# A change to a kernel

A Trainium2 kernel in raw Bass. Each change is traced through the code before it is run; then its result is given, and at the end why.

## The inputs

The reference program's inputs, by name, type and shape:

~~~text
x: float32 [12500, 128]
src: int32 [400000]
dst: int32 [400000]
edge_attr_64: float32 [400000, 64]
L0_gnn_node_W1: float32 [128, 64]
L0_gnn_node_b1: float32 [64]
L0_gnn_node_W2: float32 [64, 64]
L0_gnn_node_b2: float32 [64]
L0_gnn_edge_W1: float32 [64, 64]
L0_gnn_edge_b1: float32 [64]
L0_gnn_edge_W2: float32 [64, 64]
L0_gnn_edge_b2: float32 [64]
L0_gnn_msg_W1: float32 [192, 64]
L0_gnn_msg_b1: float32 [64]
L0_gnn_msg_W2: float32 [64, 64]
L0_gnn_msg_b2: float32 [64]
L0_gnn_upd_W1: float32 [192, 64]
L0_gnn_upd_b1: float32 [64]
L0_gnn_upd_W2: float32 [64, 128]
L0_gnn_upd_b2: float32 [128]
L0_gnn_ln_g: float32 [128]
L0_gnn_ln_b: float32 [128]
~~~

## The kernel

This version passes the check below. Parts that the changes do not touch are left out, as marked.

~~~python
import numpy as np
import concourse.bass as bass
import concourse.mybir as mybir
from contextlib import ExitStack
F32, I32 = mybir.dt.float32, mybir.dt.int32
ALU, ACT, AX = mybir.AluOpType, mybir.ActivationFunctionType, mybir.AxisListType
ds = bass.ds
P = 128
H = 64
D = 128
W = 64
TILES = 5
UE = TILES * P
HALF = UE // 2
ROUND = 25
CHUNKS = [5, 4, 4, 4, 4, 4]
SLOT_AT = [0, 5]
RING = 5
HOTS = 3
BRING = 9
BLAG = BRING - 1
LEAD = 5
GN = 500
GJ = 4
# ... lines 25 to 30 stand in the diff
def build(nc, a, out):
    with ExitStack() as stack:
        program(nc, a, out, stack)
def program(nc, a, out, stack):
    def sb(name, shape, dt):
        return stack.enter_context(nc.sbuf_tensor(name, shape, dt))
    def ps(name, shape, dt=F32):
        return stack.enter_context(nc.psum_tensor(name, shape, dt))
    def sem(name):
        return stack.enter_context(nc.semaphore(name))
    N = a["x"].shape[0]
    E = a["edgeT"].shape[1]
    UNITS = E // UE
    GROUPS = N // GN
    ROUNDS = UNITS // ROUND
    WINDOWS = -(-N // W)
    NPAD = N + W
    assert UNITS * UE == E and ROUNDS * ROUND == UNITS and GROUPS * GN == N and ROUNDS == GROUPS
    assert sum(CHUNKS) == ROUND and LEAD + max(AT.values()) < ROUND
    PAIRS = -(-N // (2 * NB))
    whole = N // (2 * NB)
    left = N - whole * 2 * NB
    assert PAIRS == whole + 1 and 0 < left <= NB and left % GJ == 0
    pair_of = [(k * 2 * NB, 2, NB) for k in range(whole)] + [(whole * 2 * NB, 1, left)]
    a_table = nc.dram_tensor("a_table", (NPAD, H), F32, kind="Internal").ap()
# ... lines 56 to 64 stand in the diff
    w_e1 = sb("w_e1", [P, P], F32)
    b_e1 = sb("b_e1", [P, 1], F32)
    w_n1 = sb("w_n1", [D, H], F32)
    b_n1 = sb("b_n1", [P, 1], F32)
    n2T = sb("n2T", [H, H], F32)
    e2T = sb("e2T", [H, H], F32)
    m2T = sb("m2T", [H, H], F32)
    wm1 = sb("wm1", [H, 3, H], F32)
    u1g = sb("u1g", [H, H], F32)
    vecs = sb("vecs", [H, 3], F32)
    b_m1 = sb("b_m1", [1, H], F32)
    ones = sb("ones", [P, P], F32)
    w_ab = sb("w_ab", [P, 2 * H], F32)
    b_ab = sb("b_ab", [P, 2, H], F32)
    w_ux = sb("w_ux", [D, H], F32)
    w_ug = sb("w_ug", [H + 1, H], F32)
    b_u1 = sb("b_u1", [H, 1], F32)
    w_u2 = sb("w_u2", [H + 1, D], F32)
# ... lines 83 to 94 stand in the diff
    SR = 3
    xT = [work[:, k * 2 * NB:(k + 1) * 2 * NB] for k in range(XR)]
# ... lines 97 to 105 stand in the diff
    dst_raw = sb("dst_raw", [P, TILES], I32)
    src_raw = sb("src_raw", [P, TILES], I32)
    dst_f = sb("dst_f", [P, TILES], F32)
    a_rows = sb("a_rows", [P, TILES, H], F32)
    iota_k = sb("iota_k", [P, W], F32)
    def piece_of_work(k, rows, shape=None):
        t = work[0:rows, k * BANK:(k + 1) * BANK]
# ... lines 113 to 123 stand in the diff
    rstd = sb("rstd", [GP, GJ], F32)
    var = sb("var", [GP, GJ], F32)
    half = sb("half", [GP, GJ], F32)
    bits = sb("bits", [GP, GJ], I32)
    p_hid = ps("p_hid", [P, 2, BANK])
# ... lines 129 to 135 stand in the diff
    p_w, p_a, p_u, p_flag = p_last[:, 0:2 * H], p_last[:, 2 * H:3 * H], p_last[0:H + 1, 3 * H:5 * H], p_last[0:1, 400:401]
    spans = [(k, min(BANK, UNITS - k), bank) for k, bank in zip(range(0, UNITS, BANK), (p_const, p_last))]
    assert spans[-1][0] + spans[-1][1] == UNITS
    CUT = BANK // 4
    pieces = [(k + at, min(CUT, c - at), at, bank) for k, c, bank in spans for at in range(0, c, CUT)]
    ends = sb("ends", [P, 2, len(pieces)], F32)
    s_wx = sem("x_layer_in")
    s_bx = sem("x_bias_in")
    s_wf = sem("first_fold_in")
    s_w = sem("weights_in")
    s_bias = sem("biases_in")
    s_dst = sem("dst_in")
    s_src = sem("src_in")
    s_x = [sem(f"x_in{i}") for i in range(XR)]
    s_const = sem("constants")
    s_pool = sem("pool_constants")
    s_fold = sem("folded")
    s_fcopy = sem("folded_copied")
    s_h = sem("hidden_psum")
    s_n1 = sem("hidden_done")
    s_ab = sem("ab_psum")
    s_abc = sem("ab_copied")
    s_sta = [sem(f"a_stored{i}") for i in range(SR)]
    s_stb = [sem(f"b_stored{i}") for i in range(SR)]
    s_pad = sem("pad_stored")
    s_sf = sem("start_float")
    s_ends = sem("piece_ends")
    s_local = sem("local_dst")
    s_sp = sem("start_spread")
    s_v = sem("vector_chain")
    s_bad = sem("bad_sum")
    s_flag = sem("flag_done")
    e_in = [sem(f"e_in{i}") for i in range(2)]
# ... lines 169 to 179 stand in the diff
    marks = {str(e.engine): sem(f"mark{n}") for n, e in enumerate((nc.sync, nc.gpsimd, nc.tensor, nc.scalar, nc.vector))}
    gen = {n: sem("gen_" + n) for n in ("in", "b", "hid_mm", "hid", "pre_mm", "pre", "msg", "hot", "sum", "done", "v")}
    bias_loads = [(vecs[:, 0:1], a["node_b2"].unsqueeze(1)), (vecs[:, 1:2], a["edge_b2"].unsqueeze(1)),
                  (b_m1[:, :], a["msg_b1"].unsqueeze(0))]
# ... lines 184 to 189 stand in the diff
        (w_e1[0:H, 0:H], a["edge_W1"]), (w_e1[H:P, H:P], a["edge_W1"]),
        (b_e1[0:H, :], a["edge_b1"].unsqueeze(1)), (b_e1[H:P, :], a["edge_b1"].unsqueeze(1)),
        (w_ux[:, :], a["upd_W1"][0:D, :]), (b_u1[:, :], a["upd_b1"].unsqueeze(1)),
        (w_u2[0:H, :], a["upd_W2"]), (w_u2[H:H + 1, :], a["upd_b2"].unsqueeze(0)),
        (ln_g[:, :], a["ln_g"].partition_broadcast(P)), (ln_b[:, :], a["ln_b"].partition_broadcast(P)),
    ]
    s_w2 = sem("later_weights_in")
    s_ux = sem("up_x_in")
    s_um = sem("up_mean")
    s_uu = sem("up_hidden_psum")
    s_uh = sem("up_hidden")
    s_ud = sem("up_psum")
    s_uv = sem("up_vector_chain")
    s_uo = sem("up_result")
    s_out = sem("out_stored")
    def stores(k, which):
        return len([n for n in range(k) if n % SR == which])
    def table_rows(table, k):
        first, gs, n = pair_of[k]
        return table[first:first + gs * n, :].rearrange("(g p j) n -> p g (j n)", g=gs, j=GJ)
    def staged(k, which):
        _, gs, n = pair_of[k]
        return to_ab[0:n // GJ, k % SR, which, 0:gs * GJ, :].rearrange("p (g j) n -> p g (j n)", j=GJ)
    def sync_nodes(eng):
        LAG = 3
        eng.dma_start(w_n1[:, :], a["node_W1"]).then_inc(s_wx, 16)
        for k in range(PAIRS + LAG):
            if k < PAIRS:
                first, gs, n = pair_of[k]
                if k >= XR:
                    eng.wait_ge(s_h, k - XR + 1)
                eng.dma_start(xT[k % XR][:, 0:gs * n], a["xT"][:, first:first + gs * n]).then_inc(s_x[k % XR], 16)
            if k == 0:
                for rows in (slice(0, H), slice(H, P)):
                    eng.dma_start(b_n1[rows, :], a["node_b1"].unsqueeze(1)).then_inc(s_bx, 16)
            if k == 1:
                for to, of in bias_loads:
                    eng.dma_start(to, of).then_inc(s_bias, 16)
            if k == 4:
                eng.dma_start(src[:, 0:FIRST], a["src"][:, 0:FIRST]).then_inc(s_src, 16)
# ... lines 230 to 233 left out
        eng.dma_start(src[:, FIRST:], a["src"][:, FIRST:]).then_inc(s_src, 16)
    def a_table_stored(eng):
        for i in range(SR):
            eng.wait_ge(s_sta[i], 16 * stores(PAIRS, i))
        eng.wait_ge(s_pad, 16)
    def pool_nodes(eng):
        eng.iota(iota[:, :], [[1, W]], base=0, channel_multiplier=0,
                 allow_small_or_imprecise_dtypes=True).then_inc(s_pool, 1)
        eng.iota(iota_p[:, :], [[0, 1]], base=-H, channel_multiplier=1,
                 allow_small_or_imprecise_dtypes=True).then_inc(s_pool, 1)
        eng.memset(pad[:, :], 0.0).then_inc(s_pool, 1)
        eng.iota(must[:, ROUND + LEAD:], [[GN, ROUNDS - 1], [0, ROUND]], base=GN, channel_multiplier=0,
                 allow_small_or_imprecise_dtypes=True).then_inc(s_pool, 1)
        eng.memset(agg[:, :], 0.0).then_inc(s_pool, 1)
        eng.wait_ge(s_pool, 3)
        eng.dma_start(a_table[N:NPAD, :], pad[:, :]).then_inc(s_pad, 16)
        for k in range(PAIRS):
            eng.wait_ge(s_abc, k + 1)
            eng.dma_start(table_rows(a_table, k), staged(k, 0)).then_inc(s_sta[k % SR], 16)
        for i in range(SR):
            eng.wait_ge(s_stb[i], 16 * stores(PAIRS, i))
    def scalar_nodes(eng):
        for to, of in first_fold:
            eng.dma_start(to, of).then_inc(s_wf, 16)
        eng.wait_ge(s_bx, 32)
        for k in range(PAIRS):
            if k < PAIRS:
                _, gs, n = pair_of[k]
                eng.wait_ge(s_h, k + 1)
                if k >= SR:
                    eng.wait_ge(s_ab, k - SR + 1)
# ... lines 265 to 270 stand in the diff
            if k == 5:
                eng.dma_start(dst[:, :], a["dst"]).then_inc(s_dst, 16)
        for to, of in later_loads:
            eng.dma_start(to, of).then_inc(s_w2, 16)
    def tensor_nodes(eng):
        mm = eng.matmul
        def node_hidden(k):
# ... lines 278 to 284 stand in the diff
            last.then_inc(s_h, 1)
        def node_tables(k):
            _, gs, n = pair_of[k]
            eng.wait_ge(s_n1, k + 1)
            if k >= 2:
                eng.wait_ge(s_abc, k - 1)
            rows = n // GJ
            for j in range(GJ):
                for g in range(gs):
                    last = mm(p_ab[k % 2][0:rows, g, j * 2 * H:(j + 1) * 2 * H],
                              n1[k % SR][g * H:(g + 1) * H, j * rows:(j + 1) * rows], w_ab[g * H:(g + 1) * H, :],
                              start=True, stop=True)
            last.then_inc(s_ab, 1)
        eng.wait_ge(s_wx, 16)
        node_hidden(0)
# ... lines 300 to 304 left out
        for k, part in enumerate((0, 0, 1)):
            mm(p_a, vecs[:, part:part + 1].to_broadcast([H, P]), wm1[:, k, :], start=k == 0, stop=False)
# ... lines 307 to 309 left out
        for k in range(PAIRS):
            if 0 < k < PAIRS - 1:
# ... lines 312 to 318 left out
            if k == STARTS_AT:
                eng.wait_ge(s_sf, 1)
                eng.wait_ge(s_fcopy, 4)
                for at, c, bank in spans:
                    last = mm(bank[:, 0:c], ones[0:1, :], startf[:, at:at + c], start=True, stop=True)
                last.then_inc(s_sp, 1)
        eng.wait_ge(s_v, 8)
        mm(p_flag, bad[:, 2:3], ones[:, 0:1], start=True, stop=True).then_inc(s_bad, 1)
        eng.wait_ge(s_abc, PAIRS)
# ... lines 328 to 330 left out
    def vector_nodes(eng):
        eng.memset(ones[:, :], 1.0).then_inc(s_const, 1)
        eng.memset(must[:, 0:ROUND + LEAD], 0.0)
        eng.memset(b_ab[:, 1, :], 0.0)
        eng.memset(w_e1[0:H, H:P], 0.0)
        eng.memset(w_e1[H:P, 0:H], 0.0).then_inc(s_const, 1)
        eng.memset(msg[:, :, :, H:2 * H], 1.0).then_inc(s_const, 1)
        eng.wait_ge(s_fold, 1)
        eng.tensor_copy(w_ab[:, :], p_w).then_inc(s_fcopy, 1)
        eng.tensor_copy(b_ab[:, 0, :], p_a).then_inc(s_fcopy, 1)
        def late_fold():
            eng.wait_ge(s_fold, 2)
            eng.tensor_copy(w_ug[:, :], p_u[:, 0:H]).then_inc(s_fcopy, 1)
            eng.tensor_copy(wa_ring[0:H, :, :], p_u[0:H, H:2 * H].unsqueeze(1).to_broadcast([H, RING, H])).then_inc(s_fcopy, 1)
        def window_starts():
            eng.wait_ge(s_dst, 16)
            first = dst[0:1, :].rearrange("p (u t) -> p u t", t=TILES)[:, :, 0]
            eng.tensor_copy(win_start[:, :], first).then_inc(s_v, 1)
            eng.tensor_copy(startf[:, :], first).then_inc(s_sf, 1)
# ... lines 350 to 359 stand in the diff
            at0, c, at, bank = pieces[piece]
            def step():
                def view(t):
                    return t.rearrange("p (u t) -> p u t", t=TILES)
                eng.wait_ge(s_v, 1)
                eng.wait_ge(s_sf, 1)
                eng.tensor_tensor(view(local(at0 * TILES, (at0 + c) * TILES)), view(dst[:, at0 * TILES:(at0 + c) * TILES]),
                                  bank[:, at:at + c].unsqueeze(2).to_broadcast([P, c, TILES]),
                                  ALU.subtract).then_inc(s_local, 1)
            return step
        def schedule():
            eng.wait_ge(s_pool, 4)
            eng.wait_ge(s_v, 3)
            eng.tensor_tensor(ahead[:, :], startf[:, :], must[:, 0:UNITS], ALU.subtract).then_inc(s_v, 1)
            eng.wait_ge(s_v, 4)
            eng.tensor_reduce(behind[:, 0:1], ahead[:, :], AX.X, ALU.min).then_inc(s_v, 1)
            eng.wait_ge(s_v, 5)
            eng.tensor_scalar(behind[:, 1:2], behind[:, 0:1], 0.0, None, ALU.is_lt).then_inc(s_v, 1)
        def marks_of_bad():
            eng.wait_ge(s_v, 6)
            eng.tensor_scalar(bad[:, 0:1], spread[:, 0:1], float(W), None, ALU.is_ge)
            eng.tensor_scalar(bad[:, 1:2], spread[:, 1:2], 0.0, None, ALU.is_lt).then_inc(s_v, 1)
            eng.wait_ge(s_v, 7)
            eng.tensor_tensor(bad[:, 2:3], bad[:, 0:1], bad[:, 1:2], ALU.add).then_inc(s_v, 1)
        def piece_end(which, op, piece):
            at0, c, _, _ = pieces[piece]
            def step():
                eng.wait_ge(s_local, piece + 1)
                eng.tensor_reduce(ends[:, which, piece:piece + 1], local(at0 * TILES, (at0 + c) * TILES), AX.X, op)\
# ... lines 389 to 394 left out
        steps = [local_dst(n) for n in range(len(pieces))]
        steps += [piece_end(0, ALU.max, n) for n in range(len(pieces))]
        steps += [piece_end(1, ALU.min, n) for n in range(len(pieces))]
        beside = {5: [late_fold], STARTS_AT - 1: [window_starts], STARTS_AT: [window_spread], STARTS_AT + 1: steps[0:2]}
        for k in range(PAIRS):
            _, gs, n = pair_of[k]
# ... lines 401 to 407 left out
            rows, parts = n // GJ, gs * GJ
            eng.tensor_tensor(to_ab[0:rows, s, :, 0:parts, :].rearrange("p t q n -> p q t n"),
                              p_ab[k % 2][0:rows, 0:gs, :].rearrange("p g (j t n) -> p (g j) t n", j=GJ, t=2),
                              b_ab[0:rows, :, :].unsqueeze(1).to_broadcast([rows, parts, 2, H]), ALU.add).then_inc(s_abc, 1)
            for step in beside.get(k, []):
                step()
        for step in steps[2:] + [both_ends, schedule, marks_of_bad, constants]:
            step()
        eng.memset(u_hid[H:H + 1, :], 1.0)
        eng.wait_ge(s_bad, 1)
        eng.tensor_copy(flags[:, 0:1], p_flag)
        eng.tensor_tensor(flags[:, 1:2], p_flag, behind[:, 1:2], ALU.add).then_inc(s_flag, 1)
    def wait_alone(eng, s, value):
        eng.wait_ge(s, value)
        eng.sem_inc(marks[str(eng.engine)], 1)
    def chunk_of(i):
        c = next(c for c in range(len(CHUNKS)) if i < sum(CHUNKS[:c + 1]))
        return c, i - sum(CHUNKS[:c])
    def spot(i):
        c, at = chunk_of(i)
        return SLOT_AT[c % 2] + at
    def chunk_value(r, c, each):
# ... lines 430 to 458 stand in the diff
                for at in sorted(steps):
# ... lines 460 to 485 stand in the diff
            if at == 0:
# ... lines 487 to 510 stand in the diff
    def hidden_mm(eng, r, i):
        c, at = chunk_of(i)
        if at == 0:
            wait_alone(eng, e_in[c % 2], chunk_value(r, c, 32))
        eng.matmul(p_hid[:, i % 2, 0:HALF], w_e1[:, :], e_ring[:, spot(i), :], start=True, stop=True)\
           .then_inc(hid_mm, 1)
    def tensor_round(eng, r, g, steps):
        hidden_mm(eng, r, 0)
        hidden_mm(eng, r, 1)
        for i in range(ROUND):
            done = r * ROUND + i + 1
            wait_alone(eng, a_in[i % RING], a_value(r, i))
            wait_alone(eng, hot_ok, done)
# ... lines 524 to 537 stand in the diff
        def front(i):
            eng.wait_ge(hid_mm, r * ROUND + i + 1)
            scalar_hidden(eng, i, i % 2).then_inc(hid_ok, 1)
        front(0)
# ... lines 542 to 549 stand in the diff
        def front(i):
            c, at = chunk_of(i)
            u = r * ROUND + i
            eng.tensor_tensor(hot_ring[:, i % HOTS, :, :],
                              dst[:, ds(u * TILES, TILES)].bitcast(F32).unsqueeze(2).to_broadcast([P, TILES, W]),
# ... lines 555 to 561 stand in the diff
            start = eng.value_load(win_start[0:1, ds(u, 1)], min_val=0, max_val=N - 1)
            eng.wait_ge(sum_mm, u + 1)
            window = agg[:, ds(start, W)]
            wait_alone(eng, sum_ok, u + 1)
# ... lines 566 to 576 stand in the diff
                steps[i](eng, g, r * ROUND + i + 1)
        add_sums(ROUND - 1)
    def nothing(eng):
        pass
    def up_load(eng, g, u):
        eng.dma_start(u_xT[:, :], a["xT"][:, ds(g * GN, GN)]).then_inc(s_ux, 16)
        eng.dma_start(u_x[:, :, :], a["x"][ds(g * GN, GN), :].rearrange("(p j) n -> p j n", j=GJ)).then_inc(s_ux, 16)
    def up_store(eng, g, u):
        wait_alone(eng, s_uo, g + 1)
        eng.dma_start(out[ds(g * GN, GN), :].rearrange("(p j) n -> p j n", j=GJ), o[:, :, :]).then_inc(s_out, 16)
    def up_stored(eng, g, u):
        wait_alone(eng, s_out, g * 16 + 16)
    def up_layer1(eng, g, u):
        wait_alone(eng, s_ux, g * 32 + 32)
        wait_alone(eng, s_um, g + 1)
        eng.matmul(p_up, w_ux[:, :], u_xT[:, :], start=True, stop=False)
        eng.matmul(p_up, w_ug[:, :], mean[:, :], start=False, stop=True).then_inc(s_uu, 1)
    def up_layer2(eng, g, u):
        wait_alone(eng, s_uh, g + 1)
        for j in range(GJ):
            last = eng.matmul(p_down[:, j * D:(j + 1) * D], u_hid[:, j:GN:GJ], w_u2[:, :], start=True, stop=True)
        last.then_inc(s_ud, 1)
    def up_hidden(eng, g, u):
        wait_alone(eng, s_uu, g + 1)
        eng.activation(u_hid[0:H, :], p_up, ACT.Silu, bias=b_u1[:, :]).then_inc(s_uh, 1)
    NEWTON = 3
    ROOT_GUESS = 0x5F3759DF
    MOMENTS = 5 + 3 * NEWTON
    LINKS = 7 + 2 * MOMENTS
    def link(eng, g, k, ins):
        ins.then_inc(s_uv, 1)
        wait_alone(eng, s_uv, g * LINKS + k)
    def up_mean(eng, g, u):
# ... lines 610 to 619 stand in the diff
        link(eng, g, k, last)
        for j in range(GJ):
            last = eng.bn_aggr(mv[:, j, :], stats[:, j, :])
        link(eng, g, k + 1, last)
        link(eng, g, k + 2, eng.tensor_scalar(var[:, :], mv[:, :, 1], EPS, None, ALU.add))
        link(eng, g, k + 3, eng.tensor_scalar(bits[:, :], var[:, :].bitcast(I32), 1, None, ALU.logical_shift_right))
        link(eng, g, k + 4, eng.tensor_scalar(rstd[:, :].bitcast(I32), bits[:, :], -1, ROOT_GUESS, ALU.mult, ALU.add))
        for n in range(NEWTON):
            m = k + 5 + 3 * n
            link(eng, g, m, eng.tensor_tensor(half[:, :], rstd[:, :], rstd[:, :], ALU.mult))
            link(eng, g, m + 1, eng.scalar_tensor_tensor(half[:, :], half[:, :], -0.5, var[:, :], ALU.mult, ALU.mult))
            link(eng, g, m + 2, eng.scalar_tensor_tensor(rstd[:, :], half[:, :], 1.5, rstd[:, :], ALU.add, ALU.mult))
    def normed(eng, to):
        for j in range(GJ):
            last = eng.tensor_scalar(to[:, j, :], y[:, j, :], mv[:, j, 0:1], rstd[:, j:j + 1], ALU.subtract, ALU.mult)
        return last
    def wide(t):
        return t[0:GP, :].unsqueeze(1).to_broadcast([GP, GJ, D])
    def up_sum(eng, g, u):
        wait_alone(eng, s_ud, g + 1)
        link(eng, g, 3, eng.tensor_tensor(y[:, :, :], p_down.rearrange("p (j n) -> p j n", n=D), u_x[:, :, :], ALU.add))
        moments(eng, g, 4)
    def up_norm1(eng, g, u):
        link(eng, g, 4 + MOMENTS, normed(eng, z))
    def up_affine(eng, g, u):
        link(eng, g, 5 + MOMENTS, eng.tensor_tensor(z[:, :, :], z[:, :, :], wide(ln_g), ALU.mult))
        link(eng, g, 6 + MOMENTS, eng.tensor_tensor(z[:, :, :], z[:, :, :], wide(ln_b), ALU.add))
    def up_sum2(eng, g, u):
        link(eng, g, 7 + MOMENTS, eng.tensor_tensor(y[:, :, :], z[:, :, :], u_x[:, :, :], ALU.add))
        moments(eng, g, 8 + MOMENTS)
    def up_norm2(eng, g, u):
        normed(eng, o).then_inc(s_uo, 1)
    sync_updates = {AT["load"]: up_load, AT["store"]: up_store, AT["stored"]: up_stored}
    tensor_updates = {AT["up"]: up_layer1, AT["down"]: up_layer2}
    scalar_updates = {AT["hidden"]: up_hidden}
    vector_updates = {AT["mean"]: up_mean, AT["sum"]: up_sum, AT["norm1"]: up_norm1, AT["affine"]: up_affine,
                      AT["sum2"]: up_sum2, AT["norm2"]: up_norm2}
    def sync_general(eng):
        with eng.Fori(0, UNITS) as u:
            wait_alone(eng, gen["done"], u + 1)
            for part in range(2):
                eng.dma_start(e_ring[part * H:(part + 1) * H, 0, :], a["edgeT"][:, ds(u * UE + part * HALF, HALF)])\
                   .then_inc(gen["in"], 16)
            eng.dma_start(src_raw[:, :], a["src"][:, ds(u * TILES, TILES)]).then_inc(gen["in"], 16)
            eng.dma_start(dst_raw[:, :], a["dst"][:, ds(u * TILES, TILES)]).then_inc(gen["in"], 16)
# ... lines 665 to 671 stand in the diff
                eng.indirect_dma_start(b_ring[:, 0, k, :], None, b_table,
                                       bass.IndirectOffsetOnAxis(ap=src_raw[:, k:k + 1], axis=0))\
                   .then_inc(gen["b"], 16)
                eng.indirect_dma_start(a_rows[:, k, :], None, a_table,
                                       bass.IndirectOffsetOnAxis(ap=dst_raw[:, k:k + 1], axis=0))\
                   .then_inc(gen["b"], 16)
    def tensor_general(eng):
        with eng.Fori(0, UNITS) as u:
            wait_alone(eng, gen["in"], 64 * u + 64)
            eng.matmul(p_hid[:, 0, 0:HALF], w_e1[:, :], e_ring[:, 0, :], start=True, stop=True).then_inc(gen["hid_mm"], 1)
            wait_alone(eng, gen["hid"], u + 1)
            for k in range(TILES):
                last = eng.matmul(p_pre[:, 0, k * H:(k + 1) * H], comb[0:H, 0, k * P:(k + 1) * P], wa_ring[0:H, 0, :],
                                  start=True, stop=True)
            last.then_inc(gen["pre_mm"], 1)
            wait_alone(eng, gen["msg"], u + 1)
            with eng.Fori(0, WINDOWS) as k:
                wait_alone(eng, gen["hot"], u * WINDOWS + k + 1)
                window_sums(eng, 0).then_inc(gen["sum"], 1)
    def scalar_general(eng):
        with eng.Fori(0, UNITS) as u:
# ... lines 693 to 707 stand in the diff
            with eng.Fori(0, WINDOWS) as k:
                here = links + 3 + 2 * k
                eng.tensor_scalar(iota_k[:, :], iota_k[:, :], float(W), None, ALU.add).then_inc(gen["v"], 1)
                wait_alone(eng, gen["v"], here + 1)
                eng.tensor_tensor(hot_ring[:, 0, :, :], dst_f[:, :].unsqueeze(2).to_broadcast([P, TILES, W]),
                                  iota_k[:, :].unsqueeze(1).to_broadcast([P, TILES, W]), ALU.is_equal)\
                   .then_inc(gen["hot"], 1)
                wait_alone(eng, gen["sum"], u * WINDOWS + k + 1)
                window = agg[:, ds(k * W, W)]
                eng.tensor_tensor(window, window, p_sum[:, 0, 0:W], ALU.add).then_inc(gen["v"], 1)
                wait_alone(eng, gen["v"], here + 2)
            eng.sem_inc(gen["done"], 1)
    with nc.Block() as block:
# ... lines 721 to 727 stand in the diff
            pool_nodes(eng)
            eng.wait_ge(s_src, 16)
            pool_gathers(eng, range(EARLY))
            eng.wait_ge(s_src, 32)
            eng.wait_ge(s_flag, 1)
            outside = eng.value_load(flags[0:1, 0:1], min_val=0, max_val=2 * P)
            with eng.If(outside == 0):
                pool_gathers(eng, range(EARLY, UNITS))
            with eng.Else():
                pool_general(eng)
# ... lines 738 to 744 stand in the diff
        @block.scalar
# ... lines 746 to 759 stand in the diff
            "upd_W1", "upd_b1", "upd_W2", "upd_b2", "ln_g", "ln_b"]
    d = {k: g[k] for k in keep}
    d["xT"] = g["x"].T
    d["edgeT"] = g["edge_attr_64"].T
    for k in ("node_W2", "edge_W2", "msg_W2"):
        d[k + "T"] = g[k].T
# ... lines 766 to 771 stand in the diff
    from concourse.bass_utils import run_bass_kernel_spmd
    nc = bacc.Bacc("TRN2", target_bir_lowering=False, num_devices=1)
    arrays = {f"in_{k}": t for k, t in _laid_out(inputs).items()}
    aps = {k[3:]: nc.dram_tensor(k, t.shape, mybir.dt.from_np(t.dtype), kind="ExternalInput").ap()
           for k, t in arrays.items()}
    out = nc.dram_tensor("out", inputs["x"].shape, F32, kind="ExternalOutput").ap()
    build(nc, aps, out)
    r = run_bass_kernel_spmd(nc, [arrays], core_ids=[0])
    return r.results[0]["out"]
~~~

## The check

Each version is built for the chip and then run in the instruction-level simulator with its race detector on. The run must end, and the outputs must be finite and agree with the reference within bounds. A version can fail by a data race, a semaphore race, a deadlock, NaN or inf, wrong values, a read of memory that it has not written, or a refusal by the build. The simulator fills memory that was never written with NaN and refuses most reads of bytes that still belong to an earlier tile.

## Change 1, to the kernel above

~~~diff
--- before.py
+++ after.py
@@ -25,6 +25,13 @@
 GP = GN // GJ
 NB = 512
 EPS = 1e-5
+SPECIAL = [2, 4, 7, 9, 12, 14, 17, 19, 22, 24]
+COLS = dict(vector=80, scalar=48)
+COLBUF = 5
+LEADIN = 3
+HALF_AT = 13
+LIST_AT = (21, 8)
+LOAD = 32
 AT = dict(load=0, mean=0, up=1, hidden=2, down=3, sum=4, norm1=5, affine=6, sum2=7, norm2=8,
           store=13, stored=15)
 BANK = 512
@@ -56,9 +63,10 @@
     b_table = nc.dram_tensor("b_table", (N, H), F32, kind="Internal").ap()
     agg = sb("agg", [P, NPAD], F32)
     dst = sb("dst", [P, E // P], I32)
+    shared = sb("shared", [P, N], F32)
+    nT, upper = shared[0:H, :], shared[H:P, :]
     src = sb("src", [P, E // P], I32)
     win_start = sb("win_start", [1, UNITS], I32)
-    win_from = sb("win_from", [P, UNITS], F32)
     flags = sb("flags", [1, 2], I32)
     iota = sb("iota", [P, W], F32)
     iota_p = sb("iota_p", [P, 1], F32)
@@ -83,12 +91,16 @@
     ln_g = sb("ln_g", [P, D], F32)
     ln_b = sb("ln_b", [P, D], F32)
     e_ring = sb("e_ring", [P, sum(CHUNKS[:2]), HALF], F32)
-    dst_ring = sb("dst_ring", [P, sum(CHUNKS[:2]), UE], I32)
+    in_ring = sum(CHUNKS[:2]) * UE
+    dst_ring = upper[:, 0:in_ring].bitcast(I32).rearrange("p (s c) -> p s c", c=UE)
+    win_from = upper[:, in_ring:in_ring + UNITS]
+    lists = upper[0:1, in_ring + UNITS:].bitcast(I32)
+    colbuf = sb("colbuf", [H, COLBUF, P], F32)
+    ident = sb("ident", [P, P], F32)
     b_ring = sb("b_ring", [P, BRING, TILES, H], F32)
     wa_ring = sb("wa_ring", [P, RING, H], F32)
     hot_ring = sb("hot_ring", [P, HOTS, TILES, W], F32)
     comb = sb("comb", [P, 2, UE], F32)
-    pre = sb("pre", [P, 2, TILES, H], F32)
     msg = sb("msg", [P, 2, TILES, 2 * H], F32)
     work = sb("work", [P, 8 * BANK], F32)
     XR = 4
@@ -97,9 +109,9 @@
     n1 = [comb[:, 0, 0:NB], comb[:, 1, 0:NB], b_ring[:, 0:2, :, :].rearrange("p s t n -> p (s t n)")[:, 0:NB]]
     to_ab = sb("to_ab", [P, SR, 2, 2 * GJ, H], F32)
     pad = sb("pad", [W, H], F32)
-    startf = sb("startf", [1, UNITS], F32)
-    ahead = sb("ahead", [1, UNITS], F32)
-    must = sb("must", [1, LEAD + ROUNDS * ROUND], F32)
+    rows = e_ring[0:1, :, :].rearrange("p s c -> p (s c)")
+    startf, ahead = rows[:, 0:UNITS], rows[:, UNITS:2 * UNITS]
+    must = rows[:, 2 * UNITS:2 * UNITS + LEAD + ROUNDS * ROUND]
     spread = sb("spread", [P, 2], F32)
     bad = sb("bad", [P, 3], F32)
     behind = sb("behind", [1, 2], F32)
@@ -113,11 +125,9 @@
         return t.rearrange("p (j n) -> p j n", n=D) if shape else t[:, 0:GN]
     u_xT = piece_of_work(0, D)
     u_x = piece_of_work(1, GP, True)
-    inv = piece_of_work(2, H)
     mean = piece_of_work(3, H + 1)
     u_hid = piece_of_work(4, H + 1)
     y = piece_of_work(5, GP, True)
-    z = piece_of_work(6, GP, True)
     o = piece_of_work(7, GP, True)
     stats = sb("stats", [GP, GJ, 6], F32)
     mv = sb("mv", [GP, GJ, 2], F32)
@@ -129,7 +139,8 @@
     p_pre = ps("p_pre", [P, 2, BANK])
     p_sum = ps("p_sum", [P, 2, BANK])
     p_last = ps("p_last", [P, BANK])
-    p_up, p_down = p_last[0:H, 0:GN], p_last[0:GP, :]
+    p_up, p_inv, p_down = p_last[0:H, 0:GN], p_last[0:H, 0:GN], p_last[0:GP, :]
+    z = p_down.rearrange("p (j n) -> p j n", n=D)
     p_const = ps("p_const", [P, BANK])
     p_iota, p_row = p_const[:, 0:W], p_const[H:P, W:W + 1]
     p_ab = [p_pre[:, :, :], p_sum[:, :, :]]
@@ -169,11 +180,15 @@
     d_in = [sem(f"dst_row_in{i}") for i in range(2)]
     a_in = [sem(f"a_in{i}") for i in range(RING)]
     b_in = [sem(f"b_in{i}") for i in range(BRING)]
+    list_in = [sem(f"column_list_in{i}") for i in range(2)]
+    lead_in = sem("first_columns_in")
+    s_nt = sem("nodes_kept")
+    col_ok = dict(vector=sem("columns_by_vector"), scalar=sem("columns_by_scalar"))
+    second_mm = sem("second_mm")
     hid_mm = sem("hid_mm")
     hid_ok = sem("hid_ok")
     hot_ok = sem("hot_ok")
     pre_mm = sem("pre_mm")
-    pre_ok = sem("pre_ok")
     msg_ok = sem("msg_ok")
     sum_mm = sem("sum_mm")
     sum_ok = sem("sum_ok")
@@ -184,6 +199,12 @@
     first_fold = [(n2T[:, :], a["node_W2T"]), (wm1[:, :, :], a["msg_W1"].rearrange("(w k) n -> k w n", k=H))]
     fold_loads = [(e2T[:, :], a["edge_W2T"]), (m2T[:, :], a["msg_W2T"]), (u1g[:, :], a["upd_W1"][D:D + H, :]),
                   (vecs[:, 2:3], a["msg_b2"].unsqueeze(1))]
+    def by(who, units):
+        return COLS[who] * len(SPECIAL) * units // ROUND
+    whole_round = {who: by(who, ROUND) for who in COLS}
+    first_cols = {who: by(who, LEADIN) for who in COLS}
+    at_list = dict(vector=0, scalar=first_cols["vector"] + whole_round["vector"])
+    assert sum(COLS.values()) == P and len(SPECIAL) % COLBUF == 0
     EARLY = BLAG
     FIRST = EARLY * TILES
     later_loads = [
@@ -265,6 +286,11 @@
                 eng.activation(n1[k % SR][0:gs * H, 0:n].rearrange("k (j p) -> k j p", j=GJ),
                                p_hid[0:gs * H, k % 2, 0:n].rearrange("k (p j) -> k j p", j=GJ),
                                ACT.Silu, bias=b_n1[0:gs * H, :]).then_inc(s_n1, 1)
+                first, _, _ = pair_of[k]
+                for g in range(gs):
+                    last = eng.activation(nT[:, first + g * n:first + (g + 1) * n], p_hid[g * H:(g + 1) * H, k % 2, 0:n],
+                                          ACT.Silu, bias=b_n1[g * H:(g + 1) * H, :])
+                last.then_inc(s_nt, 1)
             if k < len(fold_loads):
                 to, of = fold_loads[k]
                 eng.dma_start(to, of).then_inc(s_w, 16)
@@ -278,7 +304,7 @@
             _, gs, n = pair_of[k]
             eng.wait_ge(s_x[k % XR], 16 * (k // XR + 1))
             if k >= 2:
-                eng.wait_ge(s_n1, k - 1)
+                eng.wait_ge(s_nt, k - 1)
             for g in range(gs):
                 last = mm(p_hid[g * H:(g + 1) * H, k % 2, 0:n], w_n1[:, :], xT[k % XR][:, g * n:(g + 1) * n],
                           start=True, stop=True)
@@ -350,10 +376,12 @@
         def window_spread():
             eng.wait_ge(s_sp, 1)
             for at, c, bank in spans:
-                last = eng.tensor_copy(win_from[H:P, at:at + c], bank[H:P, 0:c])
+                last = eng.tensor_copy(win_from[:, at:at + c], bank[H:P, 0:c])
         def constants():
             eng.wait_ge(s_pool, 2)
             eng.wait_ge(s_local, len(pieces))
+            eng.tensor_scalar(ident[:, 0:W], iota[:, :], float(-H), iota_p[:, :], ALU.add, ALU.is_equal)
+            eng.tensor_scalar(ident[:, W:P], iota[:, :], iota_p[:, :], None, ALU.is_equal)
             eng.tensor_copy(p_iota, iota[:, :])
             eng.tensor_copy(p_row, iota_p[H:P, :]).then_inc(s_const, 1)
         def local_dst(piece):
@@ -430,29 +458,56 @@
         return each * ((len(CHUNKS) // 2) * r + c // 2 + 1)
     def b_slot(i):
         return i % BLAG if i < ROUND - 1 else BLAG
+    def gathered(i):
+        return [k for k in range(TILES) if not (i in SPECIAL and k == TILES - 1)]
     def b_value(r, i):
-        each = 16 * TILES
-        if i == ROUND - 1:
-            return each * (r + 1)
-        return each * ((ROUND // BLAG) * r + i // BLAG + 1)
+        each = [16 * len(gathered(j)) for j in range(ROUND) if b_slot(j) == b_slot(i)]
+        so_far = [16 * len(gathered(j)) for j in range(i + 1) if b_slot(j) == b_slot(i)]
+        return sum(each) * r + sum(so_far)
+    def cols_value(who, r, i):
+        k = SPECIAL.index(i)
+        chunk = next(c for c in range(-1, i) if by(who, c + 1 + LEADIN) >= COLS[who] * (k + 1))
+        return r * ROUND + chunk + 2
+    def copied_columns(eng, who, copy, first, last):
+        for q in range(first, last, LOAD):
+            n = min(LOAD, last - q)
+            _, nodes = nc.values_load_multi_w_load_instructions(
+                lists[:, at_list[who] + q:at_list[who] + q + n], engines=[eng.engine], min_val=0, max_val=N - 1,
+                skip_runtime_bounds_check_because="an edge's source is a node")
+            of = [nT[:, ds(node, 1)] for node in nodes]
+            for j in range(n):
+                if j % 3 == 0:
+                    for ap in of[j:j + 3]:
+                        eng.lower_ap(ap)
+                special, at = divmod(q + j, COLS[who])
+                at += COLS["vector"] if who == "scalar" else 0
+                end = copy(colbuf[:, special % COLBUF, at:at + 1], of[j])
+        return end
+    def list_part(who, half):
+        cut = by(who, HALF_AT + LEADIN)
+        return (first_cols[who], cut) if half == 0 else (cut, first_cols[who] + whole_round[who])
     def a_value(r, i):
         return 16 * ((ROUND // RING) * r + i // RING + 1)
-    def choose(eng, before, body, general, steps):
+    def choose(eng, first, body, general, steps, last=None):
         eng.wait_ge(s_flag, 1)
         outside = eng.value_load(flags[0:1, 0:1], min_val=0, max_val=2 * P)
         off_schedule = eng.value_load(flags[0:1, 1:2], min_val=0, max_val=2 * P + 1)
         with eng.If(off_schedule == 0):
-            before(eng)
+            first(eng)
             body(eng, 0, None, {})
             with eng.Fori(0, GROUPS - 1) as g:
                 body(eng, g + 1, g, {LEAD + at: step for at, step in steps.items()})
+            if last:
+                last(eng)
             for at in sorted(steps):
                 steps[at](eng, GROUPS - 1, ROUNDS * ROUND + 1)
         with eng.Else():
             with eng.If(outside == 0):
-                before(eng)
+                first(eng)
                 with eng.Fori(0, ROUNDS) as r:
                     body(eng, r, None, {})
+                if last:
+                    last(eng)
             with eng.Else():
                 general(eng)
             with eng.Fori(0, GROUPS) as g:
@@ -460,26 +515,49 @@
                     steps[at](eng, g, None)
     def second_layer(eng, k, i):
         return eng.matmul(p_pre[:, i % 2, k * H:(k + 1) * H], comb[:, i % 2, k * P:(k + 1) * P],
-                          wa_ring[:, i % RING, :], start=True, stop=True)
+                          wa_ring[:, i % RING, :], start=k == 0, stop=False)
+    def source_term(eng, i, slot):
+        n = len(gathered(i))
+        last = eng.matmul(p_pre[:, i % 2, 0:n * H], ident[:, :],
+                          b_ring[:, slot, 0:n, :].rearrange("p k n -> p (k n)"), start=False, stop=n == TILES)
+        if i in SPECIAL:
+            last = eng.matmul(p_pre[:, i % 2, n * H:(n + 1) * H], colbuf[:, SPECIAL.index(i) % COLBUF, :],
+                              w_ab[0:H, H:2 * H], start=False, stop=True)
+        return last
     def window_sums(eng, i):
         for k in range(TILES):
             last = eng.matmul(p_sum[:, i % 2, 0:W], msg[:, i % 2, k, :],
                               hot_ring[:, i % HOTS, k, :], start=k == 0, stop=k == TILES - 1)
         return last
-    def add_src(eng, i, slot):
-        return eng.tensor_tensor(pre[:, i % 2, :, :],
-                                 p_pre[:, i % 2, 0:TILES * H].rearrange("p (k n) -> p k n", n=H),
-                                 b_ring[:, slot, :, :], ALU.add)
-    def scalar_message(eng, i):
-        return eng.activation(msg[:, i % 2, :, 0:H], pre[:, i % 2, :, :], ACT.Silu)
+    def scalar_message(eng, i, of):
+        return eng.activation(msg[:, i % 2, :, 0:H], of, ACT.Silu)
     def scalar_hidden(eng, i, bank):
         for part in range(2):
             rows = slice(part * H, (part + 1) * H)
             last = eng.activation(comb[0:H, i % 2, part * HALF:(part + 1) * HALF], p_hid[rows, bank, 0:HALF],
                                   ACT.Silu, bias=b_e1[rows, :])
         return last
-    def sync_before(eng):
+    def load_list(eng, r, half, done):
+        for who in COLS:
+            at, to = list_part(who, half)
+            eng.dma_start(lists[:, at_list[who] + at:at_list[who] + to],
+                          a["cols_" + who][ds(r * whole_round[who] + at, to - at)].unsqueeze(0)).then_inc(done, 16)
+    def sync_first(eng):
+        for who in COLS:
+            n = first_cols[who]
+            eng.dma_start(lists[:, at_list[who]:at_list[who] + n], a["cols_" + who][0:n].unsqueeze(0)).then_inc(lead_in, 16)
+        load_list(eng, 0, 0, list_in[0])
         a_table_stored(eng)
+    def sync_last(eng):
+        eng.wait_ge(list_in[0], 32 * ROUNDS + 32)
+    def vector_first(eng):
+        eng.wait_ge(lead_in, 32)
+        eng.wait_ge(s_nt, PAIRS)
+        copied_columns(eng, "vector", eng.tensor_copy, 0, first_cols["vector"]).then_inc(col_ok["vector"], 1)
+    def scalar_first(eng):
+        eng.wait_ge(lead_in, 32)
+        eng.wait_ge(s_nt, PAIRS)
+        copied_columns(eng, "scalar", eng.copy, 0, first_cols["scalar"]).then_inc(col_ok["scalar"], 1)
     def sync_round(eng, r, g, steps):
         for i in range(ROUND):
             c, at = chunk_of(i)
@@ -487,24 +565,30 @@
                 n = CHUNKS[c]
                 first = r * (ROUND * UE) + i * UE
                 here = slice(spot(i), spot(i) + n)
-                wait_alone(eng, pre_mm, r * ROUND + i + LEAD - CHUNKS[c - 1])
+                wait_alone(eng, second_mm, r * ROUND + i + LEAD - CHUNKS[c - 1])
                 cols = a["edgeT"][:, ds(first, n * UE)].rearrange("k (u c) -> k u c", c=UE)
                 for part in range(2):
                     eng.dma_start(e_ring[part * H:(part + 1) * H, here, :], cols[:, :, part * HALF:(part + 1) * HALF])\
                        .then_inc(e_in[c % 2], 16)
-                eng.dma_start(dst_ring[H:P, here, :].rearrange("p u c -> p (u c)"),
+                eng.dma_start(dst_ring[:, here, :].rearrange("p u c -> p (u c)"),
                               a["dst_row"][ds(first, n * UE)].partition_broadcast(H)).then_inc(d_in[c % 2], 16)
             start = eng.value_load(win_start[0:1, ds(r * ROUND + i, 1)], min_val=0, max_val=N - 1)
-            wait_alone(eng, pre_mm, r * ROUND + i + 1)
+            wait_alone(eng, second_mm, r * ROUND + i + 1)
             eng.dma_start(wa_ring[H:P, i % RING, :], a_table[ds(start, W), :]).then_inc(a_in[i % RING], 16)
+            if i in LIST_AT:
+                half = LIST_AT.index(i)
+                copied = r * ROUND + (HALF_AT + 1 if half == 0 else 1)
+                wait_alone(eng, col_ok["vector"], copied)
+                wait_alone(eng, col_ok["scalar"], copied)
+                load_list(eng, r + 1 - half, half, list_in[half])
             if i in steps:
                 steps[i](eng, g, None)
     def pool_gathers(eng, units):
         for u in units:
             r, i = divmod(u, ROUND)
             if u >= BLAG:
-                wait_alone(eng, pre_ok, u - BLAG + 1)
-            for k in range(TILES):
+                wait_alone(eng, pre_mm, u - BLAG + 1)
+            for k in gathered(i):
                 eng.indirect_dma_start(b_ring[:, b_slot(i), k, :], None, b_table,
                                        bass.IndirectOffsetOnAxis(ap=src[:, u * TILES + k:u * TILES + k + 1], axis=0))\
                    .then_inc(b_in[b_slot(i)], 16)
@@ -524,14 +608,20 @@
             eng.wait_ge(hid_ok, done)
             for k in range(TILES):
                 last = second_layer(eng, k, i)
-            last.then_inc(pre_mm, 1)
+            last.then_inc(second_mm, 1)
             if i + 2 < ROUND:
                 hidden_mm(eng, r, i + 2)
             if i >= 1:
-                eng.wait_ge(msg_ok, r * ROUND + i)
+                eng.wait_ge(msg_ok, done - 1)
                 window_sums(eng, i - 1).then_inc(sum_mm, 1)
+            wait_alone(eng, b_in[b_slot(i)], b_value(r, i))
+            if i in SPECIAL:
+                for who in COLS:
+                    wait_alone(eng, col_ok[who], cols_value(who, r, i))
+            source_term(eng, i, b_slot(i)).then_inc(pre_mm, 1)
             if i in steps:
                 steps[i](eng, g, None)
+        wait_alone(eng, sum_ok, r * ROUND + ROUND - 1)
         eng.wait_ge(msg_ok, r * ROUND + ROUND)
         window_sums(eng, ROUND - 1).then_inc(sum_mm, 1)
     def scalar_round(eng, r, g, steps):
@@ -542,8 +632,12 @@
         for i in range(ROUND):
             if i + 1 < ROUND:
                 front(i + 1)
-            eng.wait_ge(pre_ok, r * ROUND + i + 1)
-            scalar_message(eng, i).then_inc(msg_ok, 1)
+            if i in (0, HALF_AT):
+                wait_alone(eng, list_in[i // HALF_AT], 32 * r + 32)
+            copied_columns(eng, "scalar", eng.copy, by("scalar", i + LEADIN), by("scalar", i + LEADIN + 1))\
+                .then_inc(col_ok["scalar"], 1)
+            eng.wait_ge(pre_mm, r * ROUND + i + 1)
+            scalar_message(eng, i, p_pre[:, i % 2, 0:TILES * H].rearrange("p (k n) -> p k n", n=H)).then_inc(msg_ok, 1)
             if i in steps:
                 steps[i](eng, g, None)
     def vector_round(eng, r, g, steps):
@@ -555,7 +649,7 @@
                               p_iota.unsqueeze(1).to_broadcast([P, TILES, W]), ALU.is_equal)
             if at == 0:
                 wait_alone(eng, d_in[c % 2], chunk_value(r, c, 16))
-            eng.scalar_tensor_tensor(comb[H:P, i % 2, :], dst_ring[H:P, spot(i), :], win_from[H:P, ds(u, 1)],
+            eng.scalar_tensor_tensor(comb[H:P, i % 2, :], dst_ring[:, spot(i), :], win_from[:, ds(u, 1)],
                                      p_row.to_broadcast([H, UE]), ALU.subtract, ALU.is_equal).then_inc(hot_ok, 1)
         def add_sums(i):
             u = r * ROUND + i
@@ -566,11 +660,14 @@
             eng.tensor_tensor(window, window, p_sum[:, i % 2, 0:W], ALU.add).then_inc(sum_ok, 1)
         front(0)
         for i in range(ROUND):
+            if i == 1:
+                wait_alone(eng, second_mm, r * ROUND + 1 + LEAD)
             if i + 1 < ROUND:
                 front(i + 1)
-            wait_alone(eng, b_in[b_slot(i)], b_value(r, i))
-            eng.wait_ge(pre_mm, r * ROUND + i + 1 + LEAD)
-            add_src(eng, i, b_slot(i)).then_inc(pre_ok, 1)
+            if i in (0, HALF_AT):
+                wait_alone(eng, list_in[i // HALF_AT], 32 * r + 32)
+            copied_columns(eng, "vector", eng.tensor_copy, by("vector", i + LEADIN), by("vector", i + LEADIN + 1))\
+                .then_inc(col_ok["vector"], 1)
             if i >= 1:
                 add_sums(i - 1)
             if i in steps:
@@ -610,10 +707,10 @@
         cols = ds(g * GN, GN)
         if u is not None:
             wait_alone(eng, sum_ok, u)
-        link(eng, g, 1, eng.tensor_scalar(inv[:, :], agg[H:2 * H, cols], 1.0, None, ALU.max))
-        link(eng, g, 2, eng.reciprocal(inv[:, :], inv[:, :]))
+        link(eng, g, 1, eng.tensor_scalar(p_inv, agg[H:2 * H, cols], 1.0, None, ALU.max))
+        link(eng, g, 2, eng.reciprocal(p_inv, p_inv))
         eng.tensor_scalar(mean[H:H + 1, :], agg[H:H + 1, cols], 1.0, None, ALU.min)
-        eng.tensor_tensor(mean[0:H, :], agg[0:H, cols], inv[:, :], ALU.mult).then_inc(s_um, 1)
+        eng.tensor_tensor(mean[0:H, :], agg[0:H, cols], p_inv, ALU.mult).then_inc(s_um, 1)
     def moments(eng, g, k):
         for j in range(GJ):
             last = eng.bn_stats(stats[:, j, :], y[:, j, :])
@@ -665,7 +762,7 @@
     def pool_general(eng):
         a_table_stored(eng)
         for u in range(EARLY):
-            eng.wait_ge(b_in[b_slot(u)], 16 * TILES)
+            eng.wait_ge(b_in[b_slot(u)], 16 * len(gathered(u)))
         with eng.Fori(0, UNITS) as u:
             wait_alone(eng, gen["in"], 64 * u + 64)
             for k in range(TILES):
@@ -693,15 +790,17 @@
             wait_alone(eng, gen["hid_mm"], u + 1)
             scalar_hidden(eng, 0, 0).then_inc(gen["hid"], 1)
             wait_alone(eng, gen["pre"], u + 1)
-            scalar_message(eng, 0).then_inc(gen["msg"], 1)
+            scalar_message(eng, 0, b_ring[:, 0, :, :]).then_inc(gen["msg"], 1)
     def vector_general(eng):
         with eng.Fori(0, UNITS) as u:
             links = u * (3 + 2 * WINDOWS)
             wait_alone(eng, gen["b"], 32 * TILES * u + 32 * TILES)
             wait_alone(eng, gen["pre_mm"], u + 1)
-            add_src(eng, 0, 0).then_inc(gen["v"], 1)
+            rows = b_ring[:, 0, :, :]
+            eng.tensor_tensor(rows, p_pre[:, 0, 0:TILES * H].rearrange("p (k n) -> p k n", n=H), rows, ALU.add)\
+               .then_inc(gen["v"], 1)
             wait_alone(eng, gen["v"], links + 1)
-            eng.tensor_tensor(pre[:, 0, :, :], pre[:, 0, :, :], a_rows[:, :, :], ALU.add).then_inc(gen["pre"], 1)
+            eng.tensor_tensor(rows, rows, a_rows[:, :, :], ALU.add).then_inc(gen["pre"], 1)
             eng.tensor_copy(dst_f[:, :], dst_raw[:, :]).then_inc(gen["v"], 1)
             eng.tensor_scalar(iota_k[:, :], iota[:, :], float(-W), None, ALU.add).then_inc(gen["v"], 1)
             wait_alone(eng, gen["v"], links + 3)
@@ -721,7 +820,7 @@
         @block.sync
         def _(eng):
             sync_nodes(eng)
-            choose(eng, sync_before, sync_round, sync_general, sync_updates)
+            choose(eng, sync_first, sync_round, sync_general, sync_updates, sync_last)
             eng.wait_ge(s_out, 16 * GROUPS)
         @block.gpsimd
         def _(eng):
@@ -738,7 +837,8 @@
         @block.tensor
         def _(eng):
             tensor_nodes(eng)
-            eng.sem_inc(pre_mm, LEAD)
+            eng.wait_ge(s_nt, PAIRS)
+            eng.sem_inc(second_mm, LEAD)
             eng.wait_ge(s_w2, 16 * len(later_loads))
             eng.wait_ge(s_const, 4)
             choose(eng, nothing, tensor_round, tensor_general, tensor_updates)
@@ -746,14 +846,14 @@
         def _(eng):
             scalar_nodes(eng)
             eng.wait_ge(s_w2, 16 * len(later_loads))
-            choose(eng, nothing, scalar_round, scalar_general, scalar_updates)
+            choose(eng, scalar_first, scalar_round, scalar_general, scalar_updates)
         @block.vector
         def _(eng):
             vector_nodes(eng)
             eng.sem_inc(sum_ok, 1)
             eng.sem_inc(gen["done"], 1)
             eng.wait_ge(s_pool, 5)
-            choose(eng, nothing, vector_round, vector_general, vector_updates)
+            choose(eng, vector_first, vector_round, vector_general, vector_updates)
 def _laid_out(inputs):
     g = {k.removeprefix("L0_gnn_"): np.asarray(t) for k, t in inputs.items()}
     keep = ["x", "node_W1", "node_b1", "node_b2", "edge_W1", "edge_b1", "edge_b2", "msg_W1", "msg_b1", "msg_b2",
@@ -766,6 +866,10 @@
     for k in ("src", "dst"):
         d[k] = g[k].reshape(-1, P).T
     d["dst_row"] = g["dst"].reshape(-1)
+    special = g["src"].reshape(-1, ROUND, TILES, P)[:, SPECIAL, TILES - 1, :]
+    for who, (first, last) in dict(vector=(0, COLS["vector"]), scalar=(COLS["vector"], P)).items():
+        part = special[:, :, first:last].reshape(special.shape[0], -1)
+        d["cols_" + who] = np.concatenate([part, np.zeros_like(part[0:1])]).reshape(-1)
     return {k: np.ascontiguousarray(t) for k, t in d.items()}
 def kernel(**inputs):
     import concourse.bacc as bacc
~~~

### Trace

1. The hunks in order.
- New constants: SPECIAL, COLS, COLBUF, LEADIN, HALF_AT, LIST_AT, LOAD.
- `shared` [P,N]: `nT` on partitions 0-63; `dst_ring`, `win_from`, `lists` on 64-127. `colbuf` and `ident` are added; `pre` goes.
- `startf`, `ahead`, `must` move into row 0 of `e_ring`. `inv` and `z` move into `p_last`.
- Semaphores: `list_in`, `lead_in`, `s_nt`, `col_ok`, `second_mm` added; `pre_ok` removed.
- Scalar node phase writes `nT`; `node_hidden` waits on `s_nt`. `constants` writes `ident`.
- `b_value`, `cols_value`, `copied_columns` and `choose` change; the source add becomes `source_term` on the tensor engine, accumulating in `p_pre`.
- The sync, pool, tensor, scalar and vector rounds are rewired; the general path adds in `b_ring[:, 0]`; the host builds `cols_*`.

2. Layout. The asserts tie N=500R and UNITS=25R; R=20 gives N=10000, UNITS=500. `in_ring` = 9*640 = 5760 and `win_from` ends at 6260, leaving 3740 words for `lists`. The lists need 96+800+57+480 = 1433. The `e_ring` row holds 2880 words; `must` ends at 1000+505 = 1505. `shared`, `colbuf` and `ident` add about 43 KB; the removed tensors free about 33 KB. The large tensors sum near 181 KB, under the roughly 208 KiB usable.

3. Does an `e_ring` load hit `startf` while it is read? Sync reaches `sync_round` only after `s_flag`. Vector raises that after `schedule` and after `window_spread` waited on `s_sp`, which the tensor reads of `startf` raise. Closed.

4. `nT`. For pair k, group g, column m of `p_hid` is node first+g*n+m, as `xT` was loaded; the copy writes that column. Bank k%2 is rewritten at k>=2 after `s_nt` >= k-1, so pair k-2 is fully read. The first `hidden_mm` follows `wait_ge(s_nt, PAIRS)`. Both column copiers wait `s_nt` too.

5. `ident`. `iota_p` is p-64. Columns 0-63 test c-64 == p-64; columns 64-127 test c-64 == p-64 through iota. Both give the identity. The writes precede the fourth `s_const` increment in the vector queue, and tensor waits for 4.

6. PSUM group. `start=k == 0` clears the bank's bits; k=1..4 find clear bits at their columns and overwrite. `source_term` then adds on set bits: 320 columns, or 256 plus 64 from `colbuf`. The Trainium skill's page on PSUM states exactly this clear, overwrite and add rule. Intervening `hidden_mm` and `window_sums` write other banks. For a special unit `b_ring` tile 4 is neither gathered nor read. `w_ab[0:H, H:2*H]` matches the b half, whose bias `b_ab[:, 1]` is zero.

7. Reuse of `p_pre`. Unit 2 writes bank 0; tensor at i=1 waited `msg_ok` >= done-1, so message 0 is done. Unit 24 uses bank 0 and so does the next round's unit 0; the round end waits `msg_ok` for all 25. Closed.

8. The lost wait of `add_src`: can vector's `front(i+1)` overwrite `comb[H:P]` under `second_layer(i-1)`? At i=1 the new wait `second_mm >= r*25+6` covers unit 0. At i=2, `add_sums(0)` waited `sum_mm` for unit 0, which tensor issued after `second_layer(1)`; matmuls complete in program order by the Trainium skill's TensorE page. The same holds up to i=23. At the round turn, `add_sums(24)` covers unit 24. Scalar's half is covered by `pre_mm(i-1)`. `hot_ring` slot (i+1)%3 needs sums i-2, also waited.

9. `p_sum`. `window_sums(i-1)` needs `add_sums(i-3)`; `hot_ok` for unit i is raised after it in the vector queue. The round's last sum has no later hot. `wait_alone(eng, sum_ok, r * ROUND + ROUND - 1)` asks 24; the counter starts at 1, so 23 adds, units 0-22, are complete. Bank 0 was unit 22's. Closed exactly. `msg[i%2]` is rewritten after `pre_mm(i)`, behind `window_sums(i-1)`.

10. Gathers. Slot 0 carries units 0, 8, 16; slot 7 carries 7, 15, 23, with 4, 5, 5 gathers, so `b_value` gives 64, 144, 224, then 224 per round. Slot 8 has unit 24 only: 64 per round. Pool waits `pre_mm` >= u-7, so unit u-8 is read and its wait has passed. `pre_mm` now starts at zero, LEAD having moved to `second_mm`. Sync's waits moved with it, and `second_layer` is the last reader of `wa_ring`, `comb` and hence `dst_ring`.

11. Column lists. Vector chunk i copies positions 32i+96 to 32i+128. Half 0 is 96-512, consumed through i=12, count 25r+14, which equals `copied`. Half 1 is 512-896, free at 25r+1. Scalar cuts are 57, 307, 537, with 537-480 = 57, so the wrap agrees. Each wait of 32r+32 is met only by both DMAs; the next load waits until both copiers passed. The last prefetch reads up to 20*800+512, inside the 21*800 array with its zero row. `sync_last` takes its completion.

12. Are columns ready, and can they be overwritten early? Unit 2 needs 80 and 48; the first copies give 96 and 57, value 1. Unit 24 needs position 800 (480): chunk 21, value 23. Special 5 shares slot 0 and starts at position 400, copied at i=9; vector has then waited `sum_mm` for unit 7, behind `source_term(7)`, so unit 2 is read. k=4, unit 12, is overwritten at i=19; special 4 of the next round at its unit 7 replaces unit 24. Scalar is held closer by `pre_mm`.

13. Could these waits form a cycle? Tensor i needs `hot_ok(i)`, `msg_ok(i-1)` and chunks at or before i-2; vector i needs `sum_mm(i-1)`, issued in tensor i. Sync at i=21 needs chunk 12, and at i=8 the previous round's last. Vector at 13 needs sync past 8, which needs `second_mm` for unit 3. No cycle.

14. Updates in `p_last`. `p_inv` is last read by the multiply that raises `s_um`, before `up_layer1` writes. `z` is written after `s_ud` and linked reads of `p_down`. Each tensor_tensor has one PSUM input, output fp32. The next `up_mean` follows `up_sum2` on the same engine through links.

15. General path. `rows` is updated in place with `gen["v"]` between; sync waits `gen["done"]` before the next unit. The early waits match `len(gathered(u))`.

16. No fault found. The riskiest access is vector's `comb` write without a per-unit wait, closed by `sum_mm` behind `second_layer`, plus the i=1 wait. The lines that define `local` are left out, and register use of `values_load_multi_w_load_instructions` with 32 values is unseen. The forecast is a pass.

Verdict before the run: it passes the check (chance of passing: 78 in 100).

### Result

The version passed the check. It also gave the right result on a Trainium2 chip.

## Why change 1 passed

A near version failed with a data race:

~~~text
PsumBankConflict: PSUM bank conflict (core 0): PE WRITE(p_sum) and the earlier DVE READ(p_sum) both use PSUM bank 4, partitions 0-31, and nothing orders them: the earlier instruction is DVE instruction #994 and engine PE is only synchronized with DVE instructions through #961.
Prior Instruction I-32572 : DVE TensorTensor out=[dt.float32@agg_set:R[DVE_tmp_32575][[12564, 128], [1, 64]]] in=[dt.float32@agg_set:R[DVE_tmp_32575][[12564, 128], [1, 64]], dt.float32@p_sum_set:[[1024, 128], [1, 64]]] op=AluOpType.add  update:S[sum_ok]++1
[cut]
~~~

From that version to this one:

~~~diff
--- before.py
+++ after.py
@@ -489,5 +489,5 @@
     def a_value(r, i):
         return 16 * ((ROUND // RING) * r + i // RING + 1)
-    def choose(eng, first, body, general, steps):
+    def choose(eng, first, body, general, steps, last=None):
         eng.wait_ge(s_flag, 1)
         outside = eng.value_load(flags[0:1, 0:1], min_val=0, max_val=2 * P)
@@ -498,4 +498,6 @@
             with eng.Fori(0, GROUPS - 1) as g:
                 body(eng, g + 1, g, {LEAD + at: step for at, step in steps.items()})
+            if last:
+                last(eng)
             for at in sorted(steps):
                 steps[at](eng, GROUPS - 1, ROUNDS * ROUND + 1)
@@ -505,4 +507,6 @@
                 with eng.Fori(0, ROUNDS) as r:
                     body(eng, r, None, {})
+                if last:
+                    last(eng)
             with eng.Else():
                 general(eng)
@@ -545,4 +549,6 @@
         load_list(eng, 0, 0, list_in[0])
         a_table_stored(eng)
+    def sync_last(eng):
+        eng.wait_ge(list_in[0], 32 * ROUNDS + 32)
     def vector_first(eng):
         eng.wait_ge(lead_in, 32)
@@ -616,4 +622,5 @@
             if i in steps:
                 steps[i](eng, g, None)
+        wait_alone(eng, sum_ok, r * ROUND + ROUND - 1)
         eng.wait_ge(msg_ok, r * ROUND + ROUND)
         window_sums(eng, ROUND - 1).then_inc(sum_mm, 1)
@@ -814,5 +821,5 @@
         def _(eng):
             sync_nodes(eng)
-            choose(eng, sync_first, sync_round, sync_general, sync_updates)
+            choose(eng, sync_first, sync_round, sync_general, sync_updates, sync_last)
             eng.wait_ge(s_out, 16 * GROUPS)
         @block.gpsimd
~~~

The easiest place to break was the last `window_sums(eng, ROUND - 1)` of a round. It writes the `p_sum` bank with index 0, last read by `add_sums(22)`.

Inside the loop, `hot_ok` for unit i follows `add_sums(i-3)` on the vector queue, so `window_sums(i-1)` is ordered. After the loop there is no later `hot_ok`: the count of 25 proves adds only through unit 21. Earlier, `msg_ok` for unit 24 followed `pre_ok` from `add_src`, which came after `add_sums(22)`. The change removes that path; the message now waits on the tensor engine's own `pre_mm`.

`wait_alone(eng, sum_ok, r * ROUND + ROUND - 1)` replaces it. `sum_ok` starts at 1, so 24 in round 0 means 23 adds, units 0 to 22.

The near version lacks this line, and its message names a PE write against a DVE `TensorTensor` read of `p_sum` that updates `sum_ok`. The message does not name the unit, but its counts fit unit 22 against the final sum: in the vector round's iteration 23, the `scalar_tensor_tensor` that raises `hot_ok` for unit 24 is followed by 32 column copies and then the add of `add_sums(22)`, 33 instructions later, and 994 - 961 is 33. The rule comes from the message, and the PSUM page agrees: two engines on one bank and quadrant need ordering. The differing `sync_last` lines concern the unconsumed list load, not this message.

The trace in hindsight. The forecast was right. Step 9 decided it and counted the new wait correctly.

Step 2 is false: "R=20 gives N=10000, UNITS=500" was a guess. The message's row of 12564 is N + 64, so N=12500, 25 rounds and 625 units. Hence `win_from` ends at 6385, `lists` has 6115 words, and `must` ends at 1880 of 2880. The additions are 53,072 bytes, not "about 43 KB"; the removals are 35,620, not "about 33 KB". The large tensors sum to about 206,000 bytes, not "near 181 KB", still under about 212,800.

Step 11 inherits it: "20*800+512" is 25*800+512 = 20512, inside 26*800 = 20800.

The result settles step 16's doubts over `local` and the register loads.

To carry over. When an add moves from the vector engine into a PSUM accumulation, trace which bank reuses its removed semaphore ordered indirectly, and recount the statement after the loop, where no later iteration's wait stands in.
